# Gated delta-rule attention layer followed by a top-two mixture of experts

A Trainium2 kernel in raw Bass, and a series of changes to it. Each change is traced through the code, then its result is given.

The kernel runs 16 key heads of gated delta-rule attention through two rings of four PSUM banks, `ring_a` and `ring_b`, and then a feed-forward layer of eight routed expert tiles and two shared ones. In the feed-forward part the sync queue loads each tile's gate, up and down weights into slots of `y`, and counts them on one `f_w_loaded{i}` semaphore per slot. The tensor engine runs `gate_up` one expert ahead of `down`. The scalar engine computes the tanh, and the vector engine forms `hT` in `hidden` and adds the weighted result into `acc` in `weigh`. The semaphores `f_gu`, `f_tanh`, `f_h`, `f_down` and `f_y` order these stages, and `f_down` also tells the loader when a slot is free.

## The inputs

The reference program's inputs, by name, type and shape:

~~~text
L0_attn_hidden_states: float32 [2, 512, 256]
L0_attn_W_qkvz: float32 [256, 12288]
L0_attn_W_ba: float32 [256, 64]
L0_attn_conv_weight: float32 [8192, 4]
L0_attn_A_log: float32 [32]
L0_attn_dt_bias: float32 [32]
L0_attn_norm_weight: float32 [128]
L0_attn_W_out: float32 [4096, 256]
L0_ffn_router_w: float32 [256, 8]
L0_ffn_w_gate: float32 [8, 256, 128]
L0_ffn_w_up: float32 [8, 256, 128]
L0_ffn_w_down: float32 [8, 128, 256]
L0_ffn_sw_gate: float32 [256, 256]
L0_ffn_sw_up: float32 [256, 256]
L0_ffn_sw_down: float32 [256, 256]
~~~

## The kernel

This version passes the check below. Parts that the changes do not touch are left out, as marked.

~~~python
from contextlib import ExitStack
import concourse.bass as bass
from concourse import mybir
F32 = mybir.dt.float32
ALU = mybir.AluOpType
ACT = mybir.ActivationFunctionType
AX = mybir.AxisListType
P = 128
NK, R, D = 16, 2, 128
NV = NK * R
B, S, H = 2, 512, 256
UNITS = B * S // P
CH = S // P
KT = H // P
M = UNITS * R
HW = 2 * D + 2 * R * D
TAPS = 4
BLK = 16
NB = P // BLK
E, FH, FS = 8, 128, 256
FT = E + FS // P
LN_EPS, RMS_EPS, L2_EPS = 1e-5, 1e-6, 1e-6
QKJ, VJ, TR_QK, BACK, GRAM, TR_V, ZJ, JOBS_A = 0, 8, 12, 16, 20, 32, 52, 28
MERGE, RECUR, OUTPUT, JOBS_B = 0, 32, 60, 68
S_G, S_NEG, S_EG, S_EGL, S_BETA, S_BK, S_NBETA, NSC = 0, 1, 2, 3, 4, 5, 6, 7
PRO_NORM, PRO_ABS, PRO_G, PRO_DVE = 2, 10, 14, 19
PRO_POOL, PRO_ACT = 5 + 3 + 6 + E + 5 + 6, 6
CONV_STEPS, BASE_STEPS, RR_STEPS = 2 * 8, 2 * BLK - 4, 2
GROUPS = (0, 2, 1, 3)
MASKED = -1e30
EP_NORMS, EP_XN2, EP_EXP, EP_COMB = (2, 6, 36), 7, 13, 34
def recurrence_jobs():
    job, k = {}, RECUR
# ... lines 34 to 42 left out
RJ = recurrence_jobs()
XTJ = [OUTPUT + 4 * (k // 2) + k % 2 for k in range(4)]
OUTJ = [j + 2 for j in XTJ]
def job_a(h, kind, i):
    j = kind + i
    if isinstance(h, int):
        if h == 0:
            j += {QKJ: 8, VJ: 4, TR_QK: 4, BACK: 4, GRAM: 4}.get(kind, 0)
        if h == NK - 1:
            j -= {TR_V: 4, ZJ: 20}.get(kind, 0)
    return j
class Steps:
    def __init__(self, eng, sem, base=0):
        self.eng, self.sem, self.base, self.k = eng, sem, base, 0
    def did(self, ins):
        ins.then_inc(self.sem, 1)
        self.k += 1
        return self.k
    def wait(self, k=None):
        self.eng.wait_ge(self.sem, self.base + (self.k if k is None else k))
def build(nc, x_in, w_qkvz, w_ba, conv_w, a_log, dt_bias, norm_w, w_out, router_w, w_gate, w_up, w_down,
          sw_gate, sw_up, sw_down, out, decay_rows, raw_blocks, inv_blocks):
    xf = x_in.rearrange("b (c p) h -> p (b c) h", p=P)
    of = out.rearrange("b (c p) h -> p (b c) h", p=P)
    with ExitStack() as ctx:
        def sb(name, shape):
            return ctx.enter_context(nc.sbuf_tensor(name, shape, F32))
        def sem(name):
            return ctx.enter_context(nc.semaphore(name))
        bank = [ctx.enter_context(nc.psum_tensor(f"bank{i}", [P, 512], F32)) for i in range(8)]
        ring_a, ring_b = bank[:4], bank[4:]
        ident = sb("ident", [P, P])
        upper = sb("upper", [P, P])
# ... lines 76 to 114 left out
        n32 = decn
        nblk = sb("nblk", [P, BLK, BLK])
        ublk = sb("ublk", [P, BLK, BLK])
        tblk = sb("tblk", [P, BLK, BLK])
        prod = sb("prod", [P, BLK * BLK])
        UT0 = sb("UT0", [P, 2, M, P])
        U0, T0 = UT0[:, 0], UT0[:, 1]
        Xm = sb("Xm", [P, M, P])
        U1 = sb("U1", [P, M, P])
        T1 = sb("T1", [P, M, P])
        U2 = U1
        st = sb("st", [P, B, R * D])
        w_ = sb("w_", [P, B, R, D])
        vn = sb("vn", [P, B, R, D])
        vd = sb("vd", [P, B, R, D])
        qs = sb("qs", [P, B, R, D])
        core = Xm
        xT = T1
        stats = sb("stats", [P, UNITS, 6])
        moments = sb("moments", [P, UNITS, 2])
        rstd = sb("rstd", [P, UNITS])
        fw = [y[:].rearrange("p a b -> p (a b)")[:, i * 3 * H:(i + 1) * 3 * H] for i in range(4)]
        w_gate_of, w_up_of = ([t[:, i * H:(i + 1) * H].rearrange("p (k c) -> p k c", k=KT) for t in fw]
                              for i in range(2))
        w_down_of = [t[:, 2 * H:3 * H] for t in fw]
        hT = [UT0[:, i].rearrange("p m i -> p (m i)")[:, 0:UNITS * P] for i in range(2)]
        thf = n16[:].rearrange("p a b -> p (a b)")[:, 0:2 * S].rearrange("p (b i) -> p b i", b=B)
        X = attn2[:, 1].rearrange("p m i -> p (m i)").rearrange("p (u h) -> p u h", u=UNITS)
        router = sb("router", [P, KT, E])
        def lin_x():
            return v[:].rearrange("p a b -> p (a b)").rearrange("p (u h) -> p u h", u=UNITS)
        rest = y[:].rearrange("p a b -> p (a b)")[:, 12 * H:]
        logits, probs, first, second = (rest[:, i * UNITS * E:(i + 1) * UNITS * E]
                                        .rearrange("p (u e) -> p u e", u=UNITS) for i in range(4))
        comb = rest[:, 4 * UNITS * E:4 * UNITS * E + UNITS * FT].rearrange("p (u e) -> p u e", u=UNITS)
        comb_e = sb("comb_e", [P, UNITS])
        best = sb("best", [P, 4, UNITS])
        s = {n: sem(n) for n in (
            "x_loaded", "params_loaded", "rows_stored", "wqk_loaded", "wv_loaded", "wz_loaded", "rows_loaded", "wo_loaded",
            "raw_stored", "raw_loaded", "inv_stored", "t0_loaded", "u0_loaded",
            "filled_a", "filled_b", "pro_filled", "pro_dve", "pro_act", "pro_pool", "gates_ready",
            "taps_qk_ready", "taps_v_ready", "sc_a_ready", "sc_b_ready", "tap_done", "tanh_done", "act_done", "sq_done", "ss_done", "rr_done",
            "z_tanh", "masked", "exp_done", "decn_done", "nmat_done", "n_ready", "base_done",
            "w_done", "vd_done", "x_gated", "sq2_done", "ss2_done", "rr2_done", "x_scaled",
            "conv_step", "base_step", "rr_step", "rr_out_step",
            "ep_dve", "ep_act", "ep_pool", "ep_pe", "router_loaded", "ep_drained", "out_stored",
            "f_w_loaded0", "f_w_loaded1", "f_w_loaded2", "f_w_loaded3", "f_gu", "f_tanh", "f_gated", "f_h", "f_down", "f_y", "comb_ready", "acc_cleared", "layer_done")}
        drained_a = [sem(f"drained_a{i}") for i in range(4)]
        drained_b = [sem(f"drained_b{i}") for i in range(4)]
        blk = ctx.enter_context(nc.Block())
        def filled_a(eng, h, kind, i):
            eng.wait_ge(s["filled_a"], h * JOBS_A + job_a(h, kind, i) + 2)
        def drained_from_a(eng, h, kind, i):
            eng.wait_ge(drained_a[i], h * (JOBS_A // 4) + job_a(h, kind, i) // 4 + 2)
        def free_a(eng, h, kind, i):
            eng.wait_ge(drained_a[i], h * (JOBS_A // 4) + job_a(h, kind, i) // 4 + 1)
        def filled_b(eng, n, j):
            eng.wait_ge(s["filled_b"], n * JOBS_B + j + 2)
        def drained_from_b(eng, n, j):
            eng.wait_ge(drained_b[j % 4], n * (JOBS_B // 4) + j // 4 + 2)
        def free_b(eng, n, j):
            eng.wait_ge(drained_b[j % 4], n * (JOBS_B // 4) + j // 4 + 1)
        def tap_of(t, j):
            return (taps_qk if j < 4 else taps_v)[:, t, (j // 2) % 2:(j // 2) % 2 + 1]
        @blk.sync
        def _(sp):
            sp.dma_start(X, xf).then_inc(s["x_loaded"], 16)
            sp.dma_start(U1[:, 0, :].rearrange("p (k c) -> p k c", k=KT), w_ba.rearrange("(k p) c -> p k c", p=P)
# ... lines 183 to 194 left out
            def columns(h, at, width):
                return w_qkvz[:, bass.ds(h * HW + at, width)].rearrange("(k p) c -> p k c", p=P)
            def load_qk(h, first=False):
                if not first:
                    filled_a(sp, h - 1, QKJ, 3)
                sp.dma_start(Wqk[:], columns(h, 0, 2 * D)).then_inc(s["wqk_loaded"], 16)
            def load_v(h, first=False):
                if not first:
                    filled_a(sp, h - 1, VJ, 3)
                sp.dma_start(Wv[:], columns(h, 2 * D, R * D)).then_inc(s["wv_loaded"], 16)
            def load_z(h):
                filled_b(sp, h - 1, OUTJ[3])
                sp.dma_start(Wz[:], columns(h, 2 * D + R * D, R * D)).then_inc(s["wz_loaded"], 16)
                sp.dma_start(Wo[:], w_out[bass.ds(h * R * D, R * D), :].rearrange("(r p) c -> p r c", p=P)
                             ).then_inc(s["wo_loaded"], 16)
            def load_rows(h, first=False):
                if not first:
                    for g in range(4):
                        drained_from_a(sp, h - 1, GRAM, g)
                for r in range(R):
                    sp.dma_start(dec.rearrange("p (u r) i -> p u r i", r=R)[:, :, r, :],
                                 decay_rows[bass.ds(h * R + r, 1), :].rearrange("h (u i) -> h u i", u=UNITS)
                                 .to_broadcast([P, UNITS, P])).then_inc(s["rows_loaded"], 16)
            def blocks_out(h):
                sp.wait_ge(s["nmat_done"], (h + 1) * 4)
                for k in range(NB):
                    sp.dma_start(raw_blocks[k].rearrange("m j i -> j m i"),
                                 nmat[k * BLK:(k + 1) * BLK, :, k * BLK:(k + 1) * BLK]
                                 ).then_inc(s["raw_stored"], 16)
                sp.wait_ge(s["raw_stored"], (h + 1) * 16 * NB)
                sp.dma_start(nblk[:], raw_blocks.rearrange("k m j i -> (k m) j i")).then_inc(s["raw_loaded"], 16)
            def blocks_back(h):
                sp.wait_ge(s["base_done"], (h + 1) * 2)
                sp.dma_start(inv_blocks[1].rearrange("k m c i -> (k m) c i"), tblk[:]).then_inc(s["inv_stored"], 16)
                sp.dma_start(inv_blocks[0].rearrange("k m c i -> (k m) c i"), ublk[:]).then_inc(s["inv_stored"], 16)
                sp.wait_ge(s["inv_stored"], (h + 1) * 32)
                for i, dst, said in ((1, T0, "t0_loaded"), (0, U0, "u0_loaded")):
                    for k in range(NB):
                        sp.dma_start(dst[k * BLK:(k + 1) * BLK, :, k * BLK:(k + 1) * BLK],
                                     inv_blocks[i, k].rearrange("m c i -> c m i")).then_inc(s[said], 16)
            def body(n, more, most):
                if more:
                    load_v(n + 1)
                if most:
                    load_qk(n + 2)
                load_z(n)
                if more:
                    blocks_out(n + 1)
                if most:
                    load_rows(n + 2)
                if more:
                    blocks_back(n + 1)
            load_qk(0, True)
            load_rows(0, True)
            load_v(0, True)
            load_qk(1)
            blocks_out(0)
            load_rows(1)
            blocks_back(0)
            with sp.Fori(0, (NK - 2) // 2) as pair:
                for parity in range(2):
                    body(pair * 2 + parity, True, True)
            body(NK - 2, True, False)
            body(NK - 1, False, False)
            filled_b(sp, NK - 1, RJ["local", UNITS - 1])
            sp.dma_start(X, xf).then_inc(s["x_loaded"], 16)
            sp.dma_start(router[:],
                         router_w.rearrange("(k p) e -> p k e", p=P)).then_inc(s["router_loaded"], 16)
            def load_tile(i, gate, up, down):
                for dst, src in ((w_gate_of[i], gate), (w_up_of[i], up), (w_down_of[i], down)):
                    sp.dma_start(dst, src).then_inc(s[f"f_w_loaded{i}"], 16)
            for e in range(FT):
                if e >= 4:
                    sp.wait_ge(s["f_down"], 4 * (e - 3))
                if e < E:
                    load_tile(e % 4, w_gate[e].rearrange("(k p) h -> p k h", p=P),
                              w_up[e].rearrange("(k p) h -> p k h", p=P), w_down[e])
                else:
                    cs = slice((e - E) * P, (e - E + 1) * P)
                    load_tile(e % 4, sw_gate[:, cs].rearrange("(k p) h -> p k h", p=P),
                              sw_up[:, cs].rearrange("(k p) h -> p k h", p=P), sw_down[cs, :])
            sp.wait_ge(s["layer_done"], 1)
            sp.dma_start(of, X).then_inc(s["out_stored"], 16)
            sp.wait_ge(s["out_stored"], 16)
        def norm(dve, steps, src, dst, pool_wait):
            for u in range(UNITS):
                t = dve.bn_stats(stats[:, u], src[:, u])
            steps.did(t)
            steps.wait()
            for u in range(UNITS):
                t = dve.bn_aggr(moments[:, u], stats[:, u])
            k = steps.did(t)
            pool_wait()
            for u in range(UNITS):
                t = dve.tensor_scalar(dst[:, u], src[:, u], moments[:, u, 0:1], rstd[:, u:u + 1],
                                      ALU.subtract, ALU.mult)
            steps.did(t)
            return k
        def rstd_of(po, steps):
            steps.did(po.tensor_scalar(rstd[:], moments[:, :, 1], 1.0, LN_EPS, ALU.mult, ALU.add))
            steps.wait()
            steps.did(po.tensor_tensor(rstd[:], rstd[:], minus_half[:, 0:UNITS], ALU.pow))
        @blk.gpsimd
        def _(po):
# ... lines 299 to 338 left out
            po.wait_ge(s["pro_act"], PRO_ACT)
            def head_scalars(h, dst, said):
                po.tensor_copy(dst[:], scal[:, :, :, bass.ds(h * R, R)]).then_inc(s[said], 1)
            def head_taps_qk(h):
                po.tensor_copy(taps_qk[:, :, 0], convT[:, :, bass.ds(h, 1)].rearrange("p t a -> p (t a)"))
                po.tensor_copy(taps_qk[:, :, 1], convT[:, :, bass.ds(h + NK, 1)].rearrange("p t a -> p (t a)")
                               ).then_inc(s["taps_qk_ready"], 1)
            def head_taps_v(h):
                po.tensor_copy(taps_v[:], convT[:, :, bass.ds(h * R + 2 * NK, R)]).then_inc(s["taps_v_ready"], 1)
            def mask_rows(h):
                po.wait_ge(s["rows_loaded"], (h + 1) * 16 * R)
                po.tensor_tensor(dec, dec, below[:].unsqueeze(1).to_broadcast([P, M, P]), ALU.add
                                 ).then_inc(s["masked"], 1)
            def decays_n(h, n=None):
                po.wait_ge(s["exp_done"], h + 1)
                if n is not None:
                    filled_b(po, n, MERGE + 15)
                po.wait_ge(s["sc_a_ready"], h + 1)
                po.tensor_tensor(decn, dec,
                                 sc_a[:, S_NBETA].rearrange("p u r -> p (u r)").unsqueeze(2).to_broadcast([P, M, P]),
                                 ALU.mult).then_inc(s["decn_done"], 1)
            def qk_rsqrt(h):
                ps = Steps(po, s["rr_step"], h * RR_STEPS)
                po.wait_ge(s["ss_done"], h * 4 + 5)
                ps.did(po.tensor_tensor(rr[:], ss[:], l2_consts[:, 0], ALU.mult))
                ps.wait()
                ps.did(po.tensor_tensor(rr[:], rr[:], l2_consts[:, 1], ALU.add))
                ps.wait()
                po.tensor_tensor(rr[:], rr[:], minus_half[:], ALU.pow).then_inc(s["rr_done"], 1)
            def half_of(t, half):
                return t.rearrange("p (b c x) -> p b c x", b=2, c=2)[:, :, half, :]
            def out_rsqrt(n, half):
                ps = Steps(po, s["rr_out_step"], n * 2 * RR_STEPS + half * RR_STEPS)
                dst = half_of(rr_out[:], half)
                po.wait_ge(s["ss2_done"], n * 4 + 2 * half + 3)
                ps.did(po.tensor_tensor(dst, half_of(ss_out[:], half), half_of(rms_consts[:, 0], half), ALU.mult))
                ps.wait()
                ps.did(po.tensor_tensor(dst, dst, half_of(rms_consts[:, 1], half), ALU.add))
                ps.wait()
                po.tensor_tensor(dst, dst, half_of(minus_half[:], half), ALU.pow).then_inc(s["rr2_done"], 1)
            def n_parts(h, dst, mask):
                for g in range(4):
                    ms = slice(4 * g, 4 * g + 4)
                    po.tensor_tensor(dst[:, ms], nmat[:, ms], mask[:].unsqueeze(1).to_broadcast([P, 4, P]),
                                     ALU.mult).then_inc(s["n_ready"], 1)
            def gate(n, half):
                for b_ in range(B):
                    drained_from_b(po, n, RJ["local", b_ * CH + 2 * half + 1])
                for k in (2 * half, 2 * half + 1):
                    g = GROUPS[k]
                    drained_from_a(po, n, ZJ, g)
                    ms = slice(4 * g, 4 * g + 4)
                    po.tensor_tensor(core[:, ms], core[:, ms], gz[:, ms], ALU.mult).then_inc(s["x_gated"], 1)
            def scale_out(n, half):
                po.wait_ge(s["rr2_done"], n * 2 + half + 1)
                for k in (2 * half, 2 * half + 1):
                    ms = slice(4 * GROUPS[k], 4 * GROUPS[k] + 4)
                    po.tensor_tensor(core[:, ms], core[:, ms], rr_out[:, ms].unsqueeze(2).to_broadcast([P, 4, D]),
                                     ALU.mult).then_inc(s["x_scaled"], 1)
# ... lines 398 to 447 left out
            for done in EP_NORMS:
                po.wait_ge(s["ep_dve"], done)
                rstd_of(po, ep)
        @blk.tensor
        def _(pe):
# ... lines 453 to 477 left out
            pe.matmul(bank[6][:, 0:256], upper[:], g_, start=True, stop=True)
            pe.matmul(bank[6][:, 256:512], ones[:], g_, start=True, stop=True).then_inc(s["pro_filled"], 1)
            for u in range(UNITS):
                mm = pe.matmul(bank[u // 4][0:NV, (u % 4) * P:(u % 4 + 1) * P], g_[:, u * NV:(u + 1) * NV], upper[:],
# ... lines 482 to 534 left out
            def by_token(h, job, first):
                for i in range(4):
                    free_a(pe, h, job, i)
                    pe.wait_ge(s["act_done"], h * 8 + first + i + 2)
                    for t in range(4):
                        mm = pe.transpose(ring_a[i][:, t * P:(t + 1) * P], y[:, first + i, t * P:(t + 1) * P],
                                          ident[:])
                    mm.then_inc(s["filled_a"], 1)
# ... lines 543 to 553 left out
            def gram(h, parity):
                for g in range(4):
                    free_a(pe, h, GRAM, g)
                    for i in range(2):
                        u = 2 * g + i
                        mm = pe.matmul(ring_a[g][:, i * 256:(i + 1) * 256], kqT[parity][:, u, 0, :],
                                       kqT[parity][:, u].rearrange("p x i -> p (x i)"), start=True, stop=True)
                    mm.then_inc(s["filled_a"], 1)
            def recur(n, c, parity, between):
# ... lines 563 to 571 left out
                for b in range(B):
# ... lines 573 to 580 left out
                    for r in range(R):
                        rhs = w_[:, b, r] if c else v[:, u * R + r]
                        mm = pe.matmul(ring_b[j % 4][:, r * D:(r + 1) * D], U2[:, u * R + r], rhs,
                                       start=True, stop=True)
# ... lines 585 to 626 left out
            def body(n, parity, more, most):
# ... lines 628 to 643 left out
                z = [lambda g=g: z_by_token(n, g) for g in range(4)]
                qk = [lambda j=j: proj(n + 2, j) for j in range(4)] if most else []
                recur(n, 0, parity, z[0:2])
                recur(n, 1, parity, z[2:4])
# ... lines 648 to 660 left out
                proj(1, j)
            by_token(0, TR_V, 4)
            with pe.Fori(0, (NK - 2) // 2) as pair:
                for parity in range(2):
                    body(pair * 2 + parity, parity, True, True)
            body(NK - 2, 0, True, False)
            body(NK - 1, 1, False, False)
            pe.wait_ge(s["ep_dve"], EP_XN2)
            for q in range(4):
                k, hf = q // 2, q % 2
                for i in range(4):
                    mm = pe.transpose(bank[q][:, i * P:(i + 1) * P], lin_x()[:, hf * 4 + i, k * P:(k + 1) * P],
                                      ident[:])
                mm.then_inc(s["ep_pe"], 1)
            pe.wait_ge(s["ep_dve"], EP_XN2 + 4)
            pe.wait_ge(s["router_loaded"], 16)
            for u in range(UNITS):
                for k in range(KT):
                    mm = pe.matmul(bank[4][:, u * E:(u + 1) * E], xnT[:, k, u * P:(u + 1) * P],
                                   router[:, k, :], start=(k == 0), stop=(k == KT - 1))
            mm.then_inc(s["ep_pe"], 1)
            def gate_up(e, i):
                pe.wait_ge(s[f"f_w_loaded{i}"], (e - i) * 12 + 48)
                for b in range(B):
                    pe.wait_ge(s["f_h"], e * 2 + b + 1)
                    for x_, w in enumerate((w_gate_of[i], w_up_of[i])):
                        for k in range(KT):
                            mm = pe.matmul(bank[2 * b + x_][:], w[:, k], xnT[:, k, b * S:(b + 1) * S],
                                           start=(k == 0), stop=(k == KT - 1))
                    mm.then_inc(s["f_gu"], 1)
            def down(e, i):
                for g in range(4):
                    pe.wait_ge(s["f_h"], e * 2 + g // 2 + 3)
                    pe.wait_ge(s["f_y"], e * 4 + g + 1)
                    for x_ in range(2):
                        u = 2 * g + x_
                        mm = pe.matmul(bank[4 + g][:, x_ * H:(x_ + 1) * H], hT[i % 2][:, u * P:(u + 1) * P],
                                       w_down_of[i], start=True, stop=True)
                    mm.then_inc(s["f_down"], 1)
            gate_up(0, 0)
            with pe.Fori(0, (FT - 2) // 4) as four:
                for i in range(1, 5):
                    gate_up(four * 4 + i, i % 4)
                    down(four * 4 + (i - 1), i - 1)
            gate_up(FT - 1, 1)
            down(FT - 2, 0)
            down(FT - 1, 1)
        @blk.scalar
        def _(a):
            pa = Steps(a, s["pro_act"])
            b3 = bank[4][:].rearrange("p (h x) -> p h x", x=4)
            beta = scal[:, S_BETA].rearrange("p u (k r) -> p (u k) r", r=R)
            a.wait_ge(s["pro_filled"], 6)
            pa.did(a.activation(beta, b3[:, :, 0:2], ACT.Exp, scale=-1.0))
            pa.did(a.activation(U1[:, 1, 0:NV], U1[:, 1, 0:NV], ACT.Exp))
            a.wait_ge(s["pro_dve"], PRO_ABS)
            e_ = T1[:, 8:10, :]
            pa.did(a.activation(e_, e_, ACT.Exp, scale=-1.0))
            pa.wait()
            pa.did(a.activation(e_, e_, ACT.Ln, bias=1.0))
            a.wait_ge(s["pro_filled"], 8)
            a.wait_ge(s["pro_dve"], PRO_G + 2)
            pa.did(a.activation(scal[:, S_EG], scal[:, S_G], ACT.Exp))
            pa.did(a.activation(T1[:, 10:14, :], T1[:, 10:14, :], ACT.Exp))
            assert pa.k == PRO_ACT
            a.wait_ge(s["pro_dve"], PRO_DVE)
            def tap(h, j):
                if j == 0:
                    a.wait_ge(s["taps_qk_ready"], h + 1)
                if j == 4:
                    a.wait_ge(s["taps_v_ready"], h + 1)
                filled_a(a, h, QKJ if j < 4 else VJ, j % 4)
                a.activation(y[:, j], ring_a[j % 4][:], ACT.Copy, scale=tap_of(TAPS - 1, j)
                             ).then_inc(s["tap_done"], 1)
            def half_tanh(h, j):
                drained_from_a(a, h, QKJ if j < 4 else VJ, j % 4)
                a.wait_ge(s["act_done"], h * 8 + (j - 1 if j > 1 else 0) + 1)
                a.activation(th[:, j % 2], y[:, j], ACT.Tanh, scale=0.5).then_inc(s["tanh_done"], 1)
            def z_tanh(h, g, more):
                filled_a(a, h, ZJ, g)
                if g >= 2:
                    drained_from_a(a, h, ZJ, g - 2)
                else:
                    a.wait_ge(s["act_done"], (h + (1 if more else 0)) * 8 + 9)
                a.activation(th[:, g % 2], ring_a[g][:], ACT.Tanh, scale=0.5).then_inc(s["z_tanh"], 1)
            def squares(h):
                for i in range(4):
                    filled_a(a, h, TR_QK, i)
                    a.wait_ge(s["ss_done"], h * 4 + (i - 1 if i > 1 else 0) + 1)
                    a.activation(sq[:, i % 2], ring_a[i][:], ACT.Square).then_inc(s["sq_done"], 1)
            def kq_by_channel(h, parity):
                for g in range(4):
                    filled_a(a, h, BACK, g)
                    a.activation(kqT[parity][:, 2 * g:2 * g + 2].rearrange("p u x i -> p (u x i)"), ring_a[g][:], ACT.Copy
                                 ).then_inc(drained_a[g], 1)
            def v_by_token(h):
                for i in range(4):
                    r, b = i // 2, i % 2
                    filled_a(a, h, TR_V, i)
                    a.activation(v[:].rearrange("p (u r) d -> p u r d", r=R)[:, b * CH:(b + 1) * CH, r, :],
                                 ring_a[i][:].rearrange("p (u d) -> p u d", d=D), ACT.Copy, scale=0.5
                                 ).then_inc(drained_a[i], 1)
            def decays(h):
                a.wait_ge(s["masked"], h + 1)
                a.wait_ge(s["sc_a_ready"], h + 1)
                for m in range(M):
                    t = a.activation(dec[:, m], dec[:, m], ACT.Exp, bias=sc_a[:, S_G, m // R, m % R:m % R + 1])
                t.then_inc(s["exp_done"], 1)
            def merge(n, step):
                for g in range(4):
                    ms = slice(4 * g, 4 * g + 4)
                    filled_b(a, n, MERGE + 4 * step + g)
                    whole = ring_b[g][:].rearrange("p (m i) -> p m i", m=4)
                    left = ring_b[g][:, 0:256].rearrange("p (m i) -> p m i", m=4)
                    dst, src = {0: (Xm[:, ms], whole), 3: (Xm[:, ms], whole), 2: (T1[:, ms], whole),
                                5: (T1[0:64, ms, 0:64], whole[0:64, :, 0:64]),
                                6: (Xm[64:P, ms, 0:64], left[64:P]),
                                7: (U2[0:64, ms, 64:P], left[0:64])}[step]
                    a.activation(dst, src, ACT.Copy).then_inc(drained_b[g], 1)
            def recur(n, c):
                for b in range(B):
# ... lines 782 to 791 left out
                for b in range(B):
# ... lines 793 to 796 left out
                    if c < CH - 1:
                        a.wait_ge(s["vd_done"], n * (UNITS - B) + c * B + b + 1)
                    else:
                        filled_b(a, n, j)
                    if 0 < c < CH - 1:
# ... lines 802 to 806 left out
            def out_squares(n, k):
                g = GROUPS[k]
                a.wait_ge(s["x_gated"], n * 4 + k + 1)
                a.wait_ge(s["ss2_done"], n * 4 + (k - 1 if k > 1 else 0) + 1)
                a.activation(sq[:, k % 2],
                             core[:, 4 * g:4 * g + 4].rearrange("p m d -> p (m d)"), ACT.Square
                             ).then_inc(s["sq2_done"], 1)
            def out_by_channel(n, half):
                for k in (2 * half, 2 * half + 1):
                    g = GROUPS[k]
                    filled_b(a, n, XTJ[k])
                    a.activation(xT[:, 4 * g:4 * g + 4].rearrange("p m d -> p (m d)"), ring_b[XTJ[k] % 4][:],
                                 ACT.Copy, scale=normw[:, 0:1]).then_inc(drained_b[XTJ[k] % 4], 1)
# ... lines 820 to 889 left out
            ea = Steps(a, s["ep_act"])
            a.wait_ge(s["ep_dve"], EP_EXP)
            ea.did(a.activation(probs, logits, ACT.Exp))
            with a.Fori(0, FT) as e:
                for b in range(B):
                    a.wait_ge(s["f_gu"], e * 2 + b + 1)
                    a.activation(thf[:, b], bank[2 * b][:], ACT.Tanh, scale=0.5).then_inc(s["f_tanh"], 1)
        @blk.vector
        def _(d):
# ... lines 899 to 908 left out
            def pool_first():
                d.wait_ge(s["pro_pool"], PRO_POOL + 2)
# ... lines 911 to 939 left out
            G = scal[:, S_G].rearrange("p u h -> p (u h)")
# ... lines 941 to 956 left out
            def conv(h, j):
                d.wait_ge(s["tap_done"], h * 8 + j + 1)
                ds = Steps(d, s["conv_step"], h * CONV_STEPS + 2 * j)
                for back in range(1, TAPS):
                    if back > 1:
                        ds.wait()
                    t = d.scalar_tensor_tensor(y[:, j, back:], ring_a[j % 4][:, 0:S - back],
                                               tap_of(TAPS - 1 - back, j), y[:, j, back:], ALU.mult, ALU.add)
# ... lines 965 to 968 left out
            def silu(h, j):
                d.wait_ge(s["tanh_done"], h * 8 + j + 1)
                d.scalar_tensor_tensor(y[:, j], th[:, j % 2], 1.0, y[:, j], ALU.add, ALU.mult
                                       ).then_inc(s["act_done"], 1)
            def z_gate(h, g):
                d.wait_ge(s["z_tanh"], h * 4 + g + 1)
                d.scalar_tensor_tensor(gz[:, 4 * g:4 * g + 4].rearrange("p m d -> p (m d)"), th[:, g % 2], 1.0,
                                       ring_a[g][:], ALU.add, ALU.mult).then_inc(drained_a[g], 1)
            def square_sums(h):
                for i in range(4):
                    d.wait_ge(s["sq_done"], h * 4 + i + 1)
                    d.tensor_reduce(ss[:, 4 * i:4 * i + 4], sq[:, i % 2].rearrange("p (u d) -> p u d", d=D), AX.X,
                                    ALU.add).then_inc(s["ss_done"], 1)
            def normalise(h, parity):
                d.wait_ge(s["rr_done"], h + 1)
                for i in range(4):
                    dst = (qhat, khat[parity])[i // 2]
                    d.tensor_tensor(dst[:, (i % 2) * CH:(i % 2 + 1) * CH],
                                    ring_a[i][:].rearrange("p (u d) -> p u d", d=D),
                                    rr[:, 4 * i:4 * i + 4].unsqueeze(2).to_broadcast([P, 4, D]), ALU.mult
                                    ).then_inc(drained_a[i], 1)
            def n_of(h):
                d.wait_ge(s["decn_done"], h + 1)
                for g in range(4):
                    filled_a(d, h, GRAM, g)
                    times_decays(g, nmat, decn, 0).then_inc(s["nmat_done"], 1)
            def a_of(h, parity):
                for g in range(4):
                    times_decays(g, attn[parity], dec, 1).then_inc(drained_a[g], 1)
            def times_decays(g, dst, by, which):
                kk = ring_a[g][:].rearrange("p (u x i) -> p u x i", x=2, i=P)
                for i in range(2):
                    ms = slice(4 * g + 2 * i, 4 * g + 2 * i + 2)
                    t = d.tensor_tensor(dst[:, ms], kk[:, i, which, :].unsqueeze(1).to_broadcast([P, R, P]),
                                        by[:, ms], ALU.mult)
                return t
            def invert_blocks(h, lo=1, hi=BLK):
# ... lines 1006 to 1008 left out
                else:
                    ds.wait()
                for i in range(lo, hi):
                    if i == 1:
                        ds.did(d.tensor_copy(ublk[:, 0:1, 1], nblk[:, 0:1, 1]))
                        ds.wait()
                        continue
                    pv = prod[:, 0:i * i].rearrange("p (c j) -> p c j", c=i)
                    ds.did(d.tensor_tensor(pv, ublk[:, 0:i, 0:i],
                                           nblk[:, 0:i, i].unsqueeze(1).to_broadcast([P, i, i]), ALU.mult))
                    ds.wait()
                    t = d.tensor_reduce(ublk[:, 0:i, i], pv, AX.X, ALU.add)
                    if i < BLK - 1:
                        ds.did(t)
                        if i < hi - 1:
                            ds.wait()
                    else:
                        t.then_inc(s["base_done"], 1)
# ... lines 1027 to 1030 left out
            def merge(n, step):
                for g in range(4):
                    ms = slice(4 * g, 4 * g + 4)
                    filled_b(d, n, MERGE + 4 * step + g)
                    d.tensor_tensor(U1[:, ms], ring_b[g][:].rearrange("p (m i) -> p m i", m=4),
                                    (U0 if step == 1 else U1)[:, ms], ALU.add).then_inc(drained_b[g], 1)
            def recur(n, c, between):
                for b in range(B):
# ... lines 1039 to 1087 left out
            def out_sums(n, k):
                g = GROUPS[k]
                d.wait_ge(s["sq2_done"], n * 4 + k + 1)
                d.tensor_reduce(ss_out[:, 4 * g:4 * g + 4],
                                sq[:, k % 2].rearrange("p (m d) -> p m d", d=D), AX.X,
                                ALU.add).then_inc(s["ss2_done"], 1)
            def accumulate(n, half):
                for k in (2 * half, 2 * half + 1):
                    g = GROUPS[k]
                    filled_b(d, n, OUTJ[k])
                    au = acc[:, 2 * g:2 * g + 2].rearrange("p u h -> p (u h)")
                    d.tensor_tensor(au, au, ring_b[OUTJ[k] % 4][:], ALU.add).then_inc(drained_b[OUTJ[k] % 4], 1)
# ... lines 1100 to 1163 left out
            silu(1, 3)
            with d.Fori(0, (NK - 2) // 2) as pair:
                for parity in range(2):
                    body(pair * 2 + parity, parity, True, True)
            body(NK - 2, 0, True, False)
            body(NK - 1, 1, False, False)
            ep = Steps(d, s["ep_dve"])
            for g in range(4):
                d.wait_ge(drained_b[g], NK * (JOBS_B // 4) + 1)
            t = d.tensor_copy(comb[:, :, E:FT], ones[:, 0:UNITS * 2].rearrange("p (u e) -> p u e", e=2))
            t.then_inc(s["ep_drained"], 1)
            d.wait_ge(s["ep_drained"], 1)
            def pool_turn(k):
                def wait():
                    d.wait_ge(s["ep_pool"], 2 * k)
                return wait
# ... lines 1180 to 1184 left out
            ep.wait()
            d.memset(acc[:], 0.0).then_inc(s["acc_cleared"], 1)
            norms.append(norm(d, ep, X, lin_x(), pool_turn(2)))
            assert ep.k == EP_XN2, ep.k
            for q in range(4):
                d.wait_ge(s["ep_pe"], q + 1)
                ep.did(d.tensor_copy(xnT[:, q // 2, (q % 2) * 512:(q % 2 + 1) * 512], bank[q][:]))
            d.wait_ge(s["ep_pe"], 5)
            lg = bank[4][:, 0:UNITS * E].rearrange("p (u e) -> p u e", e=E)
            def row(i):
                return best[:, i].unsqueeze(2).to_broadcast([P, UNITS, E])
# ... lines 1196 to 1205 left out
            ep.wait()
            src = probs
            for i, pick in enumerate((first, second)):
                ep.did(d.tensor_reduce(best[:, i], src, AX.X, ALU.max))
                ep.wait()
                ep.did(d.tensor_tensor(pick, src, row(i), ALU.is_equal))
                ep.wait()
                ep.did(d.tensor_tensor(pick, pick, rank_w[:].unsqueeze(1).to_broadcast([P, UNITS, E]), ALU.mult))
# ... lines 1214 to 1217 left out
                ep.wait()
                if i == 0:
                    src = logits
                    ep.did(d.scalar_tensor_tensor(logits, first, -2.0, probs, ALU.mult, ALU.add))
                    ep.wait()
            ep.did(d.tensor_tensor(best[:, 3], best[:, 0], best[:, 1], ALU.add))
            ep.wait()
            ep.did(d.reciprocal(best[:, 3], best[:, 3]))
            ep.did(d.tensor_tensor(first, first, row(0), ALU.mult))
            ep.did(d.tensor_tensor(second, second, row(1), ALU.mult))
            ep.wait()
            ep.did(d.tensor_tensor(first, first, second, ALU.add))
            ep.wait()
            ep.did(d.tensor_tensor(comb[:, :, 0:E], first, row(3), ALU.mult))
            ep.wait()
            ep.did(d.tensor_scalar(comb, comb, 0.5, None, ALU.mult))
            ep.wait()
            assert ep.k == EP_COMB, ep.k
            d.wait_ge(s["acc_cleared"], 1)
            def hidden(e, i):
                for b in range(B):
                    h_ = hT[i % 2][:, b * S:(b + 1) * S]
                    d.wait_ge(s["f_tanh"], e * 2 + b + 1)
                    d.scalar_tensor_tensor(h_, thf[:, b], 1.0, bank[2 * b][:], ALU.add, ALU.mult
                                           ).then_inc(s["f_gated"], 1)
                    d.wait_ge(s["f_gated"], e * 2 + b + 1)
                    d.tensor_tensor(h_, h_, bank[2 * b + 1][:], ALU.mult).then_inc(s["f_h"], 1)
            def weigh(e):
                d.wait_ge(s["f_y"], e * 4 + 4)
                d.tensor_copy(comb_e[:], comb[:, :, bass.ds(e, 1)].rearrange("p u a -> p (u a)")
                              ).then_inc(s["comb_ready"], 1)
                for g in range(4):
                    if g == 0:
                        d.wait_ge(s["comb_ready"], e + 1)
                    d.wait_ge(s["f_down"], e * 4 + g + 1)
                    for x_ in range(2):
                        u = 2 * g + x_
                        t = d.scalar_tensor_tensor(acc[:, u], bank[4 + g][:, x_ * H:(x_ + 1) * H],
                                                   comb_e[:, u:u + 1], acc[:, u], ALU.mult, ALU.add)
                    t.then_inc(s["f_y"], 1)
            hidden(0, 0)
            with d.Fori(0, (FT - 2) // 2) as pair:
                hidden(pair * 2 + 1, 1)
                weigh(pair * 2)
                hidden(pair * 2 + 2, 0)
                weigh(pair * 2 + 1)
            hidden(FT - 1, 1)
            weigh(FT - 2)
            weigh(FT - 1)
            d.wait_ge(s["f_y"], 4 * FT + 4)
            norms.append(norm(d, ep, acc[:], acc[:], pool_turn(3)))
            ep.wait()
            d.tensor_tensor(X, X, acc[:], ALU.add).then_inc(s["layer_done"], 1)
            assert tuple(norms) == EP_NORMS, norms
_INS = ["L0_attn_hidden_states", "L0_attn_W_qkvz", "L0_attn_W_ba", "L0_attn_conv_weight", "L0_attn_A_log",
        "L0_attn_dt_bias", "L0_attn_norm_weight", "L0_attn_W_out", "L0_ffn_router_w", "L0_ffn_w_gate",
        "L0_ffn_w_up", "L0_ffn_w_down", "L0_ffn_sw_gate", "L0_ffn_sw_up", "L0_ffn_sw_down"]
def kernel(**inputs):
    import numpy as np
    import concourse.bacc as bacc
    from concourse.bass_utils import run_bass_kernel_spmd
    nc = bacc.Bacc("TRN2", target_bir_lowering=False, num_devices=1)
    arrays, args = {}, []
    for name in _INS:
        a = np.ascontiguousarray(inputs[name])
        arrays[name + "_dram"] = a
        args.append(nc.dram_tensor(name + "_dram", a.shape, mybir.dt.from_np(a.dtype), kind="ExternalInput").ap())
    args.append(nc.dram_tensor("out_dram", (B, S, H), F32, kind="ExternalOutput").ap())
    args.append(nc.dram_tensor("decay_rows", (NV, UNITS * P), F32, kind="Internal").ap())
    args.append(nc.dram_tensor("raw_blocks", (NB, M, BLK, BLK), F32, kind="Internal").ap())
    args.append(nc.dram_tensor("inv_blocks", (2, NB, M, BLK, BLK), F32, kind="Internal").ap())
# ... lines 1289 to 1292 left out
~~~

## The check

Each version is built for the chip and then run in the instruction-level simulator with its race detector on. The run must end, and the outputs must be finite and agree with the reference within bounds. A version can fail by a data race (a PSUM bank conflict among them), a semaphore race, a deadlock, NaN or inf, wrong values, a read of memory that it has not written, or a refusal by the build. The simulator fills memory that was never written with NaN and refuses most reads of bytes that still belong to an earlier tile.

## Change 1, to the kernel above

This one passes the check and is taken as given; some later changes start from it.

~~~diff
--- before.py
+++ after.py
@@ -133,7 +133,7 @@
         stats = sb("stats", [P, UNITS, 6])
         moments = sb("moments", [P, UNITS, 2])
         rstd = sb("rstd", [P, UNITS])
-        fw = [y[:].rearrange("p a b -> p (a b)")[:, i * 3 * H:(i + 1) * 3 * H] for i in range(4)]
+        fw = [y[:].rearrange("p a b -> p (a b)")[:, i * 3 * H:(i + 1) * 3 * H] for i in range(2)]
         w_gate_of, w_up_of = ([t[:, i * H:(i + 1) * H].rearrange("p (k c) -> p k c", k=KT) for t in fw]
                               for i in range(2))
         w_down_of = [t[:, 2 * H:3 * H] for t in fw]
@@ -143,7 +143,7 @@
         router = sb("router", [P, KT, E])
         def lin_x():
             return v[:].rearrange("p a b -> p (a b)").rearrange("p (u h) -> p u h", u=UNITS)
-        rest = y[:].rearrange("p a b -> p (a b)")[:, 12 * H:]
+        rest = y[:].rearrange("p a b -> p (a b)")[:, 6 * H:]
         logits, probs, first, second = (rest[:, i * UNITS * E:(i + 1) * UNITS * E]
                                         .rearrange("p (u e) -> p u e", u=UNITS) for i in range(4))
         comb = rest[:, 4 * UNITS * E:4 * UNITS * E + UNITS * FT].rearrange("p (u e) -> p u e", u=UNITS)
@@ -263,16 +263,21 @@
             def load_tile(i, gate, up, down):
                 for dst, src in ((w_gate_of[i], gate), (w_up_of[i], up), (w_down_of[i], down)):
                     sp.dma_start(dst, src).then_inc(s[f"f_w_loaded{i}"], 16)
-            for e in range(FT):
-                if e >= 4:
-                    sp.wait_ge(s["f_down"], 4 * (e - 3))
-                if e < E:
-                    load_tile(e % 4, w_gate[e].rearrange("(k p) h -> p k h", p=P),
-                              w_up[e].rearrange("(k p) h -> p k h", p=P), w_down[e])
-                else:
-                    cs = slice((e - E) * P, (e - E + 1) * P)
-                    load_tile(e % 4, sw_gate[:, cs].rearrange("(k p) h -> p k h", p=P),
-                              sw_up[:, cs].rearrange("(k p) h -> p k h", p=P), sw_down[cs, :])
+            def load_expert(e, i):
+                load_tile(i, w_gate[bass.ds(e, 1)].rearrange("a (k p) h -> p (a k) h", p=P),
+                          w_up[bass.ds(e, 1)].rearrange("a (k p) h -> p (a k) h", p=P),
+                          w_down[bass.ds(e, 1)].rearrange("a p d -> p (a d)"))
+            load_expert(0, 0)
+            load_expert(1, 1)
+            with sp.Fori(1, E // 2) as pair:
+                for i in range(2):
+                    sp.wait_ge(s["f_down"], pair * 8 + (4 * i - 4))
+                    load_expert(pair * 2 + i, i)
+            for i in range(2):
+                sp.wait_ge(s["f_down"], 4 * (E + i - 1))
+                cs = slice(i * P, (i + 1) * P)
+                load_tile(i, sw_gate[:, cs].rearrange("(k p) h -> p k h", p=P),
+                          sw_up[:, cs].rearrange("(k p) h -> p k h", p=P), sw_down[cs, :])
             sp.wait_ge(s["layer_done"], 1)
             sp.dma_start(of, X).then_inc(s["out_stored"], 16)
             sp.wait_ge(s["out_stored"], 16)
@@ -679,8 +684,9 @@
                     mm = pe.matmul(bank[4][:, u * E:(u + 1) * E], xnT[:, k, u * P:(u + 1) * P],
                                    router[:, k, :], start=(k == 0), stop=(k == KT - 1))
             mm.then_inc(s["ep_pe"], 1)
+            pe.wait_ge(s["ep_dve"], EP_COMB)
             def gate_up(e, i):
-                pe.wait_ge(s[f"f_w_loaded{i}"], (e - i) * 12 + 48)
+                pe.wait_ge(s[f"f_w_loaded{i}"], e * 24 + 48 - 24 * i)
                 for b in range(B):
                     pe.wait_ge(s["f_h"], e * 2 + b + 1)
                     for x_, w in enumerate((w_gate_of[i], w_up_of[i])):
@@ -694,14 +700,15 @@
                     pe.wait_ge(s["f_y"], e * 4 + g + 1)
                     for x_ in range(2):
                         u = 2 * g + x_
-                        mm = pe.matmul(bank[4 + g][:, x_ * H:(x_ + 1) * H], hT[i % 2][:, u * P:(u + 1) * P],
+                        mm = pe.matmul(bank[4 + g][:, x_ * H:(x_ + 1) * H], hT[i][:, u * P:(u + 1) * P],
                                        w_down_of[i], start=True, stop=True)
                     mm.then_inc(s["f_down"], 1)
             gate_up(0, 0)
-            with pe.Fori(0, (FT - 2) // 4) as four:
-                for i in range(1, 5):
-                    gate_up(four * 4 + i, i % 4)
-                    down(four * 4 + (i - 1), i - 1)
+            with pe.Fori(0, (FT - 2) // 2) as pair:
+                gate_up(pair * 2 + 1, 1)
+                down(pair * 2, 0)
+                gate_up(pair * 2 + 2, 0)
+                down(pair * 2 + 1, 1)
             gate_up(FT - 1, 1)
             down(FT - 2, 0)
             down(FT - 1, 1)
@@ -1236,7 +1243,7 @@
             d.wait_ge(s["acc_cleared"], 1)
             def hidden(e, i):
                 for b in range(B):
-                    h_ = hT[i % 2][:, b * S:(b + 1) * S]
+                    h_ = hT[i][:, b * S:(b + 1) * S]
                     d.wait_ge(s["f_tanh"], e * 2 + b + 1)
                     d.scalar_tensor_tensor(h_, thf[:, b], 1.0, bank[2 * b][:], ALU.add, ALU.mult
                                            ).then_inc(s["f_gated"], 1)
~~~

## Change 2, on top of change 1

This one passes the check and is taken as given; a later change starts from it.

~~~diff
--- before.py
+++ after.py
@@ -158,7 +158,7 @@
             "w_done", "vd_done", "x_gated", "sq2_done", "ss2_done", "rr2_done", "x_scaled",
             "conv_step", "base_step", "rr_step", "rr_out_step",
             "ep_dve", "ep_act", "ep_pool", "ep_pe", "router_loaded", "ep_drained", "out_stored",
-            "f_w_loaded0", "f_w_loaded1", "f_w_loaded2", "f_w_loaded3", "f_gu", "f_tanh", "f_gated", "f_h", "f_down", "f_y", "comb_ready", "acc_cleared", "layer_done")}
+            "f_w_loaded0", "f_w_loaded1", "f_gu", "f_tanh", "f_gated", "f_h", "f_down", "f_y", "comb_ready", "acc_cleared", "layer_done")}
         drained_a = [sem(f"drained_a{i}") for i in range(4)]
         drained_b = [sem(f"drained_b{i}") for i in range(4)]
         blk = ctx.enter_context(nc.Block())
@@ -700,7 +700,7 @@
                     pe.wait_ge(s["f_y"], e * 4 + g + 1)
                     for x_ in range(2):
                         u = 2 * g + x_
-                        mm = pe.matmul(bank[4 + g][:, x_ * H:(x_ + 1) * H], hT[i][:, u * P:(u + 1) * P],
+                        mm = pe.matmul(bank[4 + g][:, x_ * H:(x_ + 1) * H], hT[i % 2][:, u * P:(u + 1) * P],
                                        w_down_of[i], start=True, stop=True)
                     mm.then_inc(s["f_down"], 1)
             gate_up(0, 0)
~~~

## Change 3, on top of change 2

~~~diff
--- before.py
+++ after.py
@@ -143,7 +143,7 @@
         router = sb("router", [P, KT, E])
         def lin_x():
             return v[:].rearrange("p a b -> p (a b)").rearrange("p (u h) -> p u h", u=UNITS)
-        rest = y[:].rearrange("p a b -> p (a b)")[:, 6 * H:]
+        rest = y[:].rearrange("p a b -> p (a b)")[:, 12 * H:]
         logits, probs, first, second = (rest[:, i * UNITS * E:(i + 1) * UNITS * E]
                                         .rearrange("p (u e) -> p u e", u=UNITS) for i in range(4))
         comb = rest[:, 4 * UNITS * E:4 * UNITS * E + UNITS * FT].rearrange("p (u e) -> p u e", u=UNITS)
@@ -700,7 +700,7 @@
                     pe.wait_ge(s["f_y"], e * 4 + g + 1)
                     for x_ in range(2):
                         u = 2 * g + x_
-                        mm = pe.matmul(bank[4 + g][:, x_ * H:(x_ + 1) * H], hT[i % 2][:, u * P:(u + 1) * P],
+                        mm = pe.matmul(bank[4 + g][:, x_ * H:(x_ + 1) * H], hT[i][:, u * P:(u + 1) * P],
                                        w_down_of[i], start=True, stop=True)
                     mm.then_inc(s["f_down"], 1)
             gate_up(0, 0)
~~~

The change starts `rest` at `12 * H` of `y` instead of `6 * H` and indexes `hT` in `down` by `i` instead of `i % 2`. Two things are to be checked: whether `logits`, `probs`, `first`, `second` and `comb` fit in `y` there and stay clear of both `fw` tiles, and whether every `i` passed to `down` names the `hT` half that `hidden` filled.

`tap` writes `y[:, j]` for eight values of `j`, each from a bank 512 columns wide, so `y` holds 4096 columns. `rest` now starts at 3072 and has 1024. `logits`, `probs`, `first` and `second` take `UNITS * E` = 64 columns each, 3072 to 3328. `comb` takes `UNITS * FT` = 80, 3328 to 3408. The two `fw` tiles are 768 columns wide and cover 0 to 1536. Each `load_tile` destination lies in that range, so no weight DMA touches `comb` while `weigh` still reads it.

The calls of `down` are `down(pair * 2, 0)`, `down(pair * 2 + 1, 1)`, `down(FT - 2, 0)` and `down(FT - 1, 1)`. Every `i` is 0 or 1, which are valid indices of the two-entry list `hT`. `hidden(0, 0)`, `hidden(pair * 2 + 1, 1)`, `hidden(pair * 2 + 2, 0)` and `hidden(FT - 1, 1)` follow the same parity: even experts fill `hT[0]` and odd experts `hT[1]`. `down` waits for `f_h` at `e * 2 + g // 2 + 3`, the count that the matching half of `hidden` brings, so it reads finished values of its own expert.

Verdict: it passes the check.

Result: the version passed the check.

## Change 4, to the kernel above

~~~diff
--- before.py
+++ after.py
@@ -679,8 +679,9 @@
                     mm = pe.matmul(bank[4][:, u * E:(u + 1) * E], xnT[:, k, u * P:(u + 1) * P],
                                    router[:, k, :], start=(k == 0), stop=(k == KT - 1))
             mm.then_inc(s["ep_pe"], 1)
+            pe.wait_ge(s["ep_dve"], EP_COMB)
             def gate_up(e, i):
-                pe.wait_ge(s[f"f_w_loaded{i}"], (e - i) * 12 + 48)
+                pe.wait_ge(s[f"f_w_loaded{i}"], e * 24 + 48 - 24 * i)
                 for b in range(B):
                     pe.wait_ge(s["f_h"], e * 2 + b + 1)
                     for x_, w in enumerate((w_gate_of[i], w_up_of[i])):
~~~

The change adds a tensor-engine wait on `ep_dve` for `EP_COMB` and makes the `f_w_loaded{i}` threshold in `gate_up` `e * 24 + 48 - 24 * i`. Two things are to be checked: whether the vector engine reaches `EP_COMB` without work that the tensor engine issues after that wait, and whether each threshold is reached by loads the sync queue can issue before that `gate_up` runs.

The vector engine's printed steps before `assert ep.k == EP_COMB, ep.k` wait for `ep_pe` at 1 to 5. The tensor engine raises these with four transpose groups and the router matmuls, all issued before the new wait. The scalar engine's `Exp` waits for `ep_dve` at `EP_EXP`. The first wait is met.

The loader still uses four slots, `e % 4`, and adds 48 per tile. Tile 4 is the second in slot 0 and brings `f_w_loaded0` to 96. With `i` = 4 the loop calls `gate_up(4, 0)`, whose threshold is now 4·24 + 48 = 144. Only tile 8 would supply the missing 48.

At that point `down` has run for experts 0, 1 and 2, so `f_down` is 12. The loader has passed its waits at 4, 8 and 12 for tiles 4, 5 and 6, and stands at 16 for tile 7. That 16 needs `down` of expert 3, which follows `gate_up(4, 0)` on the tensor queue, while tile 8 follows tile 7 on the sync queue. Each waits for the other. The scalar engine waits for `f_gu` at 9, the vector engine for `f_tanh` at 9, and the run deadlocks.

Verdict: it deadlocks.

Result: the version deadlocked.

~~~text
DeadlockException: Deadlock detected!
simulate(): machine quiescent with 10 timeline(s) still parked — deadlock:
  Core 0: PE waits for SP, SP waits for PE.
  The program has branches, so an instruction said to be still to come may never run.
  Core 0: PE is stuck at I-6683 (FusedRegOps, just before kernel.py:689): f_w_loaded0 (Sem155) is 96 and must be >= 144. SP I-394 (DMACopy, kernel.py:265) would add 16, but comes 3 instructions after I-390, where SP is stuck; 2 more instructions would add to it.
  Core 0: SP is stuck at I-390 (DMACopy, kernel.py:265): f_down (Sem163) is 12 and must be >= 16. PE I-3173 (Matmult, kernel.py:698) adds 1 on each pass of its loop, and PE is stuck in that loop at I-6683; 23 more instructions would add to it.
[cut]
~~~

## Change 5, on top of change 1

This one passes the check and is taken as given; later changes start from it.

~~~diff
--- before.py
+++ after.py
@@ -158,7 +158,7 @@
             "w_done", "vd_done", "x_gated", "sq2_done", "ss2_done", "rr2_done", "x_scaled",
             "conv_step", "base_step", "rr_step", "rr_out_step",
             "ep_dve", "ep_act", "ep_pool", "ep_pe", "router_loaded", "ep_drained", "out_stored",
-            "f_w_loaded0", "f_w_loaded1", "f_w_loaded2", "f_w_loaded3", "f_gu", "f_tanh", "f_gated", "f_h", "f_down", "f_y", "comb_ready", "acc_cleared", "layer_done")}
+            "f_w_loaded0", "f_w_loaded1", "f_gu", "f_tanh", "f_gated", "f_h", "f_down", "f_y", "comb_ready", "acc_cleared", "layer_done")}
         drained_a = [sem(f"drained_a{i}") for i in range(4)]
         drained_b = [sem(f"drained_b{i}") for i in range(4)]
         blk = ctx.enter_context(nc.Block())
~~~

## Change 6, on top of change 5

~~~diff
--- before.py
+++ after.py
@@ -1250,7 +1250,6 @@
                     d.wait_ge(s["f_gated"], e * 2 + b + 1)
                     d.tensor_tensor(h_, h_, bank[2 * b + 1][:], ALU.mult).then_inc(s["f_h"], 1)
             def weigh(e):
-                d.wait_ge(s["f_y"], e * 4 + 4)
                 d.tensor_copy(comb_e[:], comb[:, :, bass.ds(e, 1)].rearrange("p u a -> p (u a)")
                               ).then_inc(s["comb_ready"], 1)
                 for g in range(4):
~~~

The change removes the `f_y` wait at the head of `weigh`, leaving the `comb_ready` and `f_down` waits. Two things are to be checked: whether the `comb_e` copy is ordered after the previous `weigh`'s reads of `comb_e`, and whether the `f_down` wait, through the `f_y` wait in `down`, orders each `acc` update after the previous expert's write of the same units.

The copy in `weigh` writes all eight columns of `comb_e`, and the eight updates behind it read them one by one. Between two calls inside the loop stands a `hidden`, whose `f_gated` wait is on an instruction queued behind the earlier updates in the strictly FIFO vector queue. After the loop `weigh(FT - 2)` and `weigh(FT - 1)` are adjacent.

In `weigh(FT - 2)` the `comb_ready` wait at 9 covers that call's own copy. Its `f_down` waits ask for 33 to 36, and the `down` behind them waited for `f_y` at 33 to 36. Four `f_y` counts precede the first `weigh`, since the removed wait asked for 4 there before any call had added, so expert 7 supplies exactly those. Expert 8's updates raise 37 to 40, which the vector engine no longer waits for before expert 9's copy. The write to `comb_e` is unordered against expert 8's reads, starting with its first update, and that is a data race.

The second place holds: `down` waits for `f_y` at `e * 4 + g + 1`, the previous expert's group g, before its matmuls raise `f_down`, so `acc` is ordered.

Verdict: it fails with a data race.

Result: the version failed with a data race.

~~~text
RaceCondition: Single-core race (core 0)
WRITE(comb_e) without proper synchronization with prior op READ(comb_e) which is DVE instruction #2509, but this WRITE is only synchronized with DVE instructions through #2508.
Prior Instruction I-6443 : DVE TensorScalarPtr wait:S[f_down]>=33 out=[dt.float32@acc_set:[[2048, 128], [1, 256]]] in=[dt.float32@bank4_set:[[512, 128], [1, 256]], dt.float32@comb_e_set:[[8, 128], [1, 1]], dt.float32@acc_set:[[2048, 128], [1, 256]]] op0=AluOpType.mult reverse0=False op1=AluOpType.add reverse1=False apply_transpose=False is_tensor_scalar_addr=False is_scalar_tensor_tensor=True is_tensor_tensor_scan=False negate_second_output=False 
Current Instruction I-6454 : DVE TensorCopy out=[dt.float32@comb_e_set:[[8, 128], [1, 8]]] in=[dt.float32@y_set+1801:[[4096, 128], [10, 8]]]  update:S[comb_ready]++1
~~~
